# A change to a kernel

A Trainium2 kernel in raw Bass. Each change is traced through the code before it is run; then its result is given, and at the end why.

## The inputs

From the reference program:

~~~python
kernel_name = 'mk_dlrm_tower_d1_rec_r8_a581c6'
~~~

The reference program's inputs, by name, type and shape:

~~~text
r_dense_features: float32 [2048, 128]
ids: int32 [2048, 26]
tbl_0: float32 [1250, 128]
tbl_1: float32 [125000, 128]
tbl_2: float32 [12500, 128]
tbl_3: float32 [1250, 128]
tbl_4: float32 [1000, 128]
tbl_5: float32 [1250, 128]
tbl_6: float32 [1250, 128]
tbl_7: float32 [12500, 128]
tbl_8: float32 [1250, 128]
tbl_9: float32 [1000, 128]
tbl_10: float32 [1250, 128]
tbl_11: float32 [1000, 128]
tbl_12: float32 [1000, 128]
tbl_13: float32 [12500, 128]
tbl_14: float32 [1000, 128]
tbl_15: float32 [1250, 128]
tbl_16: float32 [1250, 128]
tbl_17: float32 [12500, 128]
tbl_18: float32 [12500, 128]
tbl_19: float32 [1250, 128]
tbl_20: float32 [1000, 128]
tbl_21: float32 [1000, 128]
tbl_22: float32 [1250, 128]
tbl_23: float32 [12500, 128]
tbl_24: float32 [12500, 128]
tbl_25: float32 [1000, 128]
W_top1: float32 [607, 512]
b_top1: float32 [512]
W_top2: float32 [512, 256]
b_top2: float32 [256]
W_top3: float32 [256, 1]
~~~

## The kernel

This version passes the check below. Parts that the changes do not touch are left out, as marked.

~~~python
from contextlib import ExitStack
import concourse.bass as bass
from concourse import mybir
BATCH, DIM = 2048, 128
ROWS = (1250, 125000, 12500, 1250, 1000, 1250, 1250, 12500, 1250, 1000, 1250, 1000, 1000, 12500, 1000, 1250,
        1250, 12500, 12500, 1250, 1000, 1000, 1250, 12500, 12500, 1000)
FIELDS = len(ROWS)
SHORT, LONG = 1000, 1250
LONGS = [f for f in range(FIELDS) if ROWS[f] == LONG][:1]
ONE_HOT = [f for f in range(FIELDS) if ROWS[f] == SHORT] + LONGS
GATHERED = [f for f in range(FIELDS) if f not in ONE_HOT]
PART_ROWS = 125
EVEN_ROWS = PART_ROWS // 16 * 16
VECTORS = FIELDS + 1
DENSE = VECTORS - 1
PAIRS = VECTORS * (VECTORS - 1) // 2
DELTAS = VECTORS // 2
TILE = 128
TILES = 2
CHUNK = TILES * TILE
CHUNKS = BATCH // CHUNK
ALL_TILES = CHUNKS * TILES
LAST = CHUNKS - 1
BANK = 512
QUADS = 4
STRIP = 32
PRODUCT_ROWS = STRIP * (QUADS - 1) + VECTORS
CHUNK_GROUPS = CHUNK // QUADS
STEP_GROUPS = 16
TILE_STEPS = TILE // QUADS // STEP_GROUPS
CHUNK_STEPS = TILES * TILE_STEPS
BATCH_SIZES = (4, 4, 4, 4, 1)
TILE_ROWS = len(GATHERED)
TILE_BATCHES = len(BATCH_SIZES)
assert sum(BATCH_SIZES) == TILE_ROWS
CHUNK_BATCHES = TILES * TILE_BATCHES
RING = TILES * TILE_ROWS
TILE_SLOTS = 3
PAIR = BANK // CHUNK
HOT = len(ONE_HOT)
HOT_PAIRS = -(-HOT // PAIR)
WIDTHS = [min(PAIR, HOT - PAIR * j) for j in range(HOT_PAIRS)]
PARTS = [ROWS[ONE_HOT[PAIR * j]] // PART_ROWS for j in range(HOT_PAIRS)]
FIRST_PART = [sum(WIDTHS[n] * PARTS[n] for n in range(j)) for j in range(HOT_PAIRS + 1)]
FIRST_MASK = [sum(PARTS[:j]) for j in range(HOT_PAIRS + 1)]
MASKS = FIRST_MASK[-1]
COPIED_PARTS = 2 * BANK // DIM
MASK_RING = 8
ID_RING = 5
BANKS = 4
assert CHUNK_STEPS == BANKS
KINDS = [ROWS[SHORT_] // PART_ROWS for SHORT_ in (ONE_HOT[0], ONE_HOT[-1])]
HIDDEN1, HIDDEN2 = 512, 256
PAIR_TILES = 3
PAIR_ROWS = PAIRS // PAIR_TILES
KTILES = PAIR_TILES + 1
MTILES1, MTILES2 = HIDDEN1 // 128, HIDDEN2 // 128
HALVES = 2
HALF = CHUNK // HALVES
HALF_GROUPS = CHUNK_GROUPS // HALVES
Y_ROWS = STRIP + 1
WRAP = VECTORS + DELTAS - 1
SLOT = QUADS * CHUNK_GROUPS
SLOTS = VECTORS * WRAP + (VECTORS + 1) * (VECTORS - 1) + 1
FIRST_SLOT = VECTORS * (WRAP - DELTAS)
QUAD_DMAS = 3
SCRATCH_DMAS = QUAD_DMAS * QUADS
def tile_batch(b):
    first = sum(BATCH_SIZES[:b])
    return range(first, first + BATCH_SIZES[b])
def batch_of_row(g):
    tile, v = divmod(g, TILE_ROWS)
    return tile * TILE_BATCHES + max(b for b in range(TILE_BATCHES) if tile_batch(b)[0] <= v)
def part_of(h, k):
    j, m = divmod(h, PAIR)
    return FIRST_PART[j] + m * PARTS[j] + k
def build(nc, dense, ids, ids_of_field, tables, w1, b1, w2, b2, w3, out):
    fp32, fp32r, int32 = mybir.dt.float32, mybir.dt.float32r, mybir.dt.int32
    ALU, ACT = mybir.AluOpType, mybir.ActivationFunctionType
    scratch = [nc.dram_tensor(f"scratch{n}", (SLOTS, QUADS, CHUNK_GROUPS), fp32, kind="Internal").ap()
               for n in range(2)]
    with ExitStack() as ctx:
        def sb(name, shape, dt=fp32):
            return ctx.enter_context(nc.sbuf_tensor(name, shape, dt))
        def ps(name, shape):
            return ctx.enter_context(nc.psum_tensor(name, shape, fp32))
        def sem(name):
            return ctx.enter_context(nc.semaphore(name))
        identity = sb("identity", [128, 128])
        row_of_int = sb("row_of_int", [128, sum(KINDS)], int32)
        ids_sb = sb("ids_sb", [TILE, ALL_TILES, FIELDS], int32)
        hot_ids = sb("hot_ids", [128, ID_RING, PAIR * CHUNK], int32)
        masks = sb("masks", [PART_ROWS, MASK_RING, PAIR * CHUNK], fp32r)
        high = sb("high", [PART_ROWS, FIRST_PART[-1], DIM], fp32r)
        low = sb("low", [PART_ROWS, FIRST_PART[-1], DIM], fp32r)
        rows = sb("rows", [TILE, RING, DIM])
        vectors = sb("vectors", [DIM, TILE_SLOTS * TILE, VECTORS])
        products = sb("products", [128, VECTORS, CHUNK_GROUPS])
        dense_sb = sb("dense_sb", [DIM, 2, CHUNK])
        features = sb("features", [128, KTILES, CHUNK])
        w1_sb = sb("w1_sb", [128, KTILES, HIDDEN1])
        w2_sb = sb("w2_sb", [128, MTILES1, HIDDEN2])
        w3_sb = sb("w3_sb", [128, MTILES2])
        b1_sb = sb("b1_sb", [128, MTILES1])
# ... lines 105 to 114 left out
        def stage(h):
            for place, hs in spare:
                if h in hs:
                    at = sum(PARTS[before // PAIR] for before in hs[:hs.index(h)]) * DIM
                    return place[:, at:at + PARTS[h // PAIR] * DIM].rearrange("p (k d) -> p k d", d=DIM)
        moved = ps("moved", [128, BANK])
        banks = ps("banks", [128, BANKS, BANK])
        mlp = ps("mlp", [128, 2, BANK])
        copied = mlp[:, :, :].rearrange("p a b -> p (a b)").rearrange("p (k d) -> p k d", d=DIM)
        row_of = ps("row_of", [128, BANK])
        ids_loaded = [sem(f"ids_loaded{n}") for n in range(2)]
        hot_ids_loaded = [sem(f"hot_ids_loaded{n}") for n in range(ID_RING)]
        dense_loaded = [sem(f"dense_loaded{n}") for n in range(2)]
        table_loaded = [sem(f"table_loaded{n}") for n in range(HOT)]
        weights_loaded = sem("weights_loaded")
        constants_made = sem("constants_made")
        rows_loaded = [sem(f"rows_loaded{b}") for b in range(CHUNK_BATCHES)]
        rows_numbered = sem("rows_numbered")
        high_made = sem("high_made")
        table_copied = sem("table_copied")
        low_made = sem("low_made")
        weights_summed = sem("weights_summed")
        mask_made = sem("mask_made")
        mask_used = sem("mask_used")
# ... lines 139 to 141 left out
        batch_ready = sem("batch_ready")
# ... lines 143 to 156 left out
        WEIGHTS = 7
        CONSTANTS = 4
        def of_tile(t):
            return t % TILE_SLOTS * TILE
        def of_chunk(c, v, count):
            first, second = of_tile(TILES * c), of_tile(TILES * c + 1)
            whole = vectors[:, first:first + 1, v:v + 1]
            return bass.AP(whole.tensor, whole.offset,
                           [list(whole.ap[0]), [1, count], [(second - first) * VECTORS, TILES], [VECTORS, TILE]])
# ... lines 166 to 179 left out
        def groups_of(half):
            return slice(half * HALF_GROUPS, (half + 1) * HALF_GROUPS)
        def samples_of(half):
            return slice(half * HALF, (half + 1) * HALF)
        block = ctx.enter_context(nc.Block())
        @block.sync
        def _(sp):
            def load_ids(n, tiles):
                sp.dma_start(ids_sb[:, tiles, :],
                             ids[tiles.start * TILE:tiles.stop * TILE, :].rearrange("(t p) f -> p t f", p=TILE))\
                    .then_inc(ids_loaded[n], 16)
            def load_table(h):
                table, parts = tables[ONE_HOT[h]], PARTS[h // PAIR]
                for p in (slice(0, EVEN_ROWS), slice(EVEN_ROWS, PART_ROWS)):
                    sp.dma_start(stage(h)[p, :, :],
                                 table[p.start * parts:p.stop * parts, :].rearrange("(p k) d -> p k d", k=parts))\
                        .then_inc(table_loaded[h], 16)
            def load_hot_ids(c, j):
                n = c * HOT_PAIRS + j
                if c >= CHUNKS:
                    return
                if n >= ID_RING:
                    c_, j_ = divmod(n - ID_RING, HOT_PAIRS)
                    sp.wait_ge(mask_made, c_ * MASKS + FIRST_MASK[j_ + 1])
                first, size = j * PAIR * CHUNK, WIDTHS[j] * CHUNK
                sp.dma_start(hot_ids[:, n % ID_RING, 0:size],
                             ids_of_field[c:c + 1, first:first + size].broadcast_to([128, size])).then_inc(hot_ids_loaded[n % ID_RING], 16)
            def load_dense(c):
                if c >= CHUNKS:
                    return
                if c >= 2:
                    sp.wait_ge(dense_kept, c - 1)
                sp.dma_start(dense_sb[:, c % 2, :], dense[c * DIM:(c + 1) * DIM, :]).then_inc(dense_loaded[c % 2], 16)
            def write_products(c):
                sp.wait_ge(step_kept, (c + 1) * CHUNK_STEPS)
                if c >= 2:
                    sp.wait_ge(pairs_loaded, 16 * (c - 1))
                for q in range(QUADS):
                    write_quad(sp, c, q, scratch_written)
            def load_pairs(c):
                sp.wait_ge(scratch_written, 16 * SCRATCH_DMAS * (c + 1))
                if c:
                    sp.wait_ge(first_ready, MTILES1 * c)
                sp.dma_start(features[0:PAIR_ROWS, 0:PAIR_TILES, :],
                             scratch[c % 2][FIRST_SLOT:FIRST_SLOT + PAIRS, :, :]
                             .rearrange("(k p) q g -> p k (q g)", p=PAIR_ROWS)).then_inc(pairs_loaded, 16)
            def store_y(c):
                if c < 0:
                    return
                sp.wait_ge(y_kept, c + 1)
                for half in range(HALVES):
                    first = c * CHUNK + half * HALF
                    sp.dma_start(out[first:first + HALF, :].rearrange("b o -> o b"),
                                 hidden2[half * STRIP:half * STRIP + 1, 1, 0:HALF]).then_inc(out_written, 16)
            def write_last(half):
                sp.wait_ge(step_kept, LAST * CHUNK_STEPS + (half + 1) * TILE_STEPS)
                if half == 0:
                    sp.wait_ge(pairs_loaded, 16 * (LAST - 1))
                for q in range(QUADS if half == 0 else QUADS // 2):
                    write_quad(sp, LAST, q, scratch_written, half)
            def load_last(half):
                if half:
                    sp.wait_ge(scratch_written, 16 * (SCRATCH_DMAS * (LAST + 2) - QUADS // 2 * QUAD_DMAS))
                    sp.wait_ge(last_written, 16 * QUADS // 2 * QUAD_DMAS)
                else:
                    sp.wait_ge(scratch_written, 16 * SCRATCH_DMAS * (LAST + 1))
                    sp.wait_ge(first_ready, MTILES1 * LAST)
                sp.dma_start(features[0:PAIR_ROWS, 0:PAIR_TILES, samples_of(half)],
                             scratch[LAST % 2][FIRST_SLOT:FIRST_SLOT + PAIRS, :, :]
                             .rearrange("(k p) q g -> p k (q g)", p=PAIR_ROWS)[:, :, samples_of(half)])\
                    .then_inc(half_loaded[half], 16)
            def store_last(half):
                first = LAST * CHUNK + half * HALF
                sp.wait_ge(y_kept, LAST + half + 1)
                sp.dma_start(out[first:first + HALF, :].rearrange("b o -> o b"),
                             hidden2[0:1, 1, samples_of(half)]).then_inc(out_written, 16)
# ... lines 256 to 274 left out
            load_dense(1)
            sp.wait_ge(low_made, HOT)
            sp.wait_ge(mask_used, MASKS + 1)
            for into, source in (
                (w1_sb[0:PAIR_ROWS, 0:PAIR_TILES, :], w1[0:PAIRS, :].rearrange("(k p) n -> p k n", p=PAIR_ROWS)),
                (w1_sb[:, PAIR_TILES, :], w1[PAIRS:PAIRS + DIM, :]),
                (w1_again, w1[PAIRS + DIM:PAIRS + 2 * DIM, :]),
                (w2_sb[:, :, :], w2.rearrange("(k p) n -> p k n", p=128)),
                (w3_sb[:, :], w3),
                (b1_sb[:, :], b1),
                (b2_sb[:, :], b2),
            ):
                sp.dma_start(into, source).then_inc(weights_loaded, 16)
            def chunk(i):
                write_products(i - 1)
                load_pairs(i - 1)
                load_hot_ids(i + 1, 0)
                load_hot_ids(i + 1, 1)
                load_dense(i + 1)
                store_y(i - 2)
                load_hot_ids(i + 1, 2)
                load_hot_ids(i + 1, 3)
                load_hot_ids(i + 1, 4)
            for i in range(1, CHUNKS):
# ... lines 299 to 305 left out
            store_last(1)
            sp.wait_ge(out_written, 16 * HALVES * CHUNKS)
        @block.gpsimd
        def _(pool):
            nc.gpsimd.memset(identity[:, :], 0.0).then_inc(constants_made, 1)
            for n, parts in enumerate(KINDS):
                first = sum(KINDS[:n])
                nc.gpsimd.iota(row_of_int[:, first:first + parts], pattern=[[1, parts]], base=0,
                               channel_multiplier=parts)\
                    .then_inc(constants_made, 1)
            pool.wait_ge(constants_made, CONSTANTS - 1)
            nc.gpsimd.affine_select(out=identity[:, :], in_=identity[:, :], compare_op=ALU.not_equal, fill=1.0,
                                    base=0, pattern=[[-1, 128]], channel_multiplier=1).then_inc(constants_made, 1)
            def gather(tile, b):
                last = tile * TILE_ROWS + tile_batch(b)[-1]
                if last >= RING:
                    pool.wait_ge(batch_ready, batch_of_row(last - RING) + 1)
                for v in tile_batch(b):
                    f = GATHERED[v]
                    pool.indirect_dma_start(
                        rows[:, (tile * TILE_ROWS + v) % RING, :], None, tables[f][:, :],
                        bass.IndirectOffsetOnAxis(ap=ids_sb[:, tile, f:f + 1], axis=0),
                    ).then_inc(rows_loaded[tile % TILES * TILE_BATCHES + b], 16)
            for tile in range(ALL_TILES):
                if tile == 0:
                    pool.wait_ge(ids_loaded[0], 16)
                if tile == TILES:
                    pool.wait_ge(ids_loaded[1], 16)
                for b in range(TILE_BATCHES):
                    gather(tile, b)
        @block.tensor
        def _(pe):
            def turn(t, b):
                if t >= ALL_TILES:
                    return
                n = t * TILE_BATCHES + b
                batch = tile_batch(b)
                pe.wait_ge(rows_loaded[t % TILES * TILE_BATCHES + b], (t // TILES + 1) * 16 * len(batch))
                if n:
                    pe.wait_ge(batch_kept, n)
                for m, v in enumerate(batch):
                    last = nc.tensor.transpose(moved[:, m * TILE:(m + 1) * TILE],
                                               rows[:, (t * TILE_ROWS + v) % RING, :], identity[:, :])
                last.then_inc(batch_ready, 1)
            def look_up(c, j):
                if c == 0:
                    pe.wait_ge(low_made, PAIR * j + WIDTHS[j])
                elif j < BANKS:
                    pe.wait_ge(step_kept, (c - 1) * CHUNK_STEPS + j + 1)
                if j >= BANKS:
                    pe.wait_ge(pair_kept, c * HOT_PAIRS + j - BANKS + 1)
                for k in range(PARTS[j]):
                    mask = c * MASKS + FIRST_MASK[j] + k
                    pe.wait_ge(mask_made, mask + 1)
                    for m in range(WIDTHS[j]):
                        for part in (high, low):
                            last = nc.tensor.matmul(banks[:, j % BANKS, m * CHUNK:(m + 1) * CHUNK], part[:, part_of(j * PAIR + m, k), :],
                                                    masks[:, mask % MASK_RING, m * CHUNK:(m + 1) * CHUNK],
                                                    start=(part is high and m == 0 and k == 0),
                                                    stop=(part is low and m == WIDTHS[j] - 1 and k == PARTS[j] - 1))
                    last.then_inc(mask_used, 1)
            def multiply(c, s):
                if s == 0:
                    pe.wait_ge(batch_kept, c * CHUNK_BATCHES + TILE_BATCHES)
                    pe.wait_ge(pair_kept, (c + 1) * HOT_PAIRS)
                    pe.wait_ge(dense_placed, c + 1)
                if s == TILE_STEPS:
                    pe.wait_ge(batch_kept, (c + 1) * CHUNK_BATCHES)
                t, of_step = divmod(s, TILE_STEPS)
                for g in range(STEP_GROUPS):
                    at = of_tile(c * TILES + t) + (of_step * STEP_GROUPS + g) * QUADS
                    for q in range(QUADS):
                        one = vectors[:, at + q, :]
                        to = q * STRIP
                        last = nc.tensor.matmul(banks[to:to + VECTORS, s, g * VECTORS:(g + 1) * VECTORS],
                                                one, one, start=True, stop=True, tile_position=(0, to))
                last.then_inc(step_ready, 1)
            def first_layer(c, m):
                if c < 0:
# ... lines 385 to 395 left out
                for k in range(KTILES):
                    height = PAIR_ROWS if k < PAIR_TILES else DIM
                    last = nc.tensor.matmul(mlp[:, m % 2, 0:CHUNK], w1_sb[0:height, k, m * 128:(m + 1) * 128],
                                            features[0:height, k, :], start=(k == 0), stop=(k == KTILES - 1))
                last.then_inc(first_ready, 1)
            def second_layer(c, m):
                if c < 0:
                    return
                if m == 0:
                    pe.wait_ge(first_kept, MTILES1 * (c + 1))
                for k in range(MTILES1):
                    last = nc.tensor.matmul(mlp[:, m, 0:CHUNK], w2_sb[:, k, m * 128:(m + 1) * 128], hidden1[:, k, :],
                                            start=(k == 0), stop=(k == MTILES1 - 1))
                last.then_inc(second_ready, 1)
            def last_layer(c):
                if c < 0:
                    return
                for m in range(MTILES2):
                    pe.wait_ge(second_kept, MTILES2 * c + m + 1)
                    for half in range(HALVES):
                        to = half * STRIP
                        last = nc.tensor.matmul(mlp[to:to + 1, 0, 0:HALF], w3_sb[:, m:m + 1],
                                                hidden2[:, m, :].rearrange("d (q g) -> d q g", q=QUADS)[:, :, groups_of(half)],
                                                start=(m == 0), stop=(m == MTILES2 - 1),
                                                tile_position=(0, to))
                last.then_inc(y_ready, 1)
            def first_of_half(half, m, ks):
                place = banks[:, m % 2, 0:HALF] if half == 0 else \
                    (mlp[:, 0, 0:HALF], mlp[:, 1, 0:HALF], row_of[:, 0:HALF], banks[:, 0, 0:HALF])[m]
                if half == 0 and m == 0:
                    pe.wait_ge(half_loaded[0], 16)
                    pe.wait_ge(dense_kept, CHUNKS)
                    pe.wait_ge(step_kept, LAST * CHUNK_STEPS + TILE_STEPS)
                if half == 0 and m >= 2:
# ... lines 430 to 432 left out
                if half and m == 2:
                    pe.wait_ge(mask_made, CHUNKS * MASKS)
                if half and PAIR_TILES not in ks:
                    pe.wait_ge(half_loaded[1], 16)
# ... lines 437 to 441 left out
                if PAIR_TILES - 1 in ks:
                    last.then_inc(first_ready, 1)
            def second_of_half(half):
                firsts = MTILES1 * (LAST + half)
                pe.wait_ge(step_kept, CHUNKS * CHUNK_STEPS)
                if half:
                    pe.wait_ge(second_kept, MTILES2 * CHUNKS)
                for k in range(MTILES1):
                    pe.wait_ge(first_kept, firsts + k + 1)
# ... lines 451 to 456 left out
            def last_of_half(half):
                if half:
                    pe.wait_ge(y_kept, CHUNKS)
                pe.wait_ge(second_kept, MTILES2 * (CHUNKS + half))
                for m in range(MTILES2):
                    last = nc.tensor.matmul(moved[0:1, 0:HALF], w3_sb[:, m:m + 1],
                                            hidden2[:, m, samples_of(half)],
                                            start=(m == 0), stop=(m == MTILES2 - 1))
                last.then_inc(y_ready, 1)
# ... lines 466 to 504 left out
            def second_chunk():
                turn(2, 0)
                look_up(1, 1)
                turn(2, 1)
                look_up(1, 2)
                turn(2, 2)
                look_up(1, 3)
                turn(2, 3)
                look_up(1, 4)
                turn(2, 4)
                end_of_chunk(1)
            def chunk(i):
                a = TILES * i
                turn(a, 0)
                look_up(i, 1)
                last_layer(i - 2)
                turn(a, 1)
                look_up(i, 2)
                turn(a, 2)
                look_up(i, 3)
                turn(a, 3)
                look_up(i, 4)
                turn(a, 4)
                end_of_chunk(i)
            def end_of_chunk(i):
                b = TILES * i + 1
                first_layer(i - 1, 0)
                multiply(i, 0)
                turn(b, 0)
                first_layer(i - 1, 1)
                multiply(i, 1)
                turn(b, 1)
                first_layer(i - 1, 2)
                turn(b, 2)
                first_layer(i - 1, 3)
                turn(b, 3)
                second_layer(i - 1, 0)
                turn(b, 4)
                if i < LAST:
                    second_layer(i - 1, 1)
                    multiply(i, 2)
                    look_up(i + 1, 0)
                    multiply(i, 3)
# ... lines 548 to 554 left out
        def _(dve):
            def split(h):
                dve.wait_ge(high_made, h + 1)
                dve.wait_ge(table_copied, h + 1)
                for first, last, whole in ((0, COPIED_PARTS, copied), (COPIED_PARTS, PARTS[h // PAIR], stage(h))):
                    if first < last:
                        p = slice(part_of(h, first), part_of(h, last))
                        done = nc.vector.tensor_tensor(low[:, p, :], whole[0:PART_ROWS, first:last, :],
                                                       high[:, p, :].bitcast(fp32), ALU.subtract)
                done.then_inc(low_made, 1)
            def make_masks(c, j, ks=None):
                n = c * HOT_PAIRS + j
                dve.wait_ge(hot_ids_loaded[n % ID_RING], 16 * (n // ID_RING + 1))
                for k in ks or range(PARTS[j]):
                    mask = c * MASKS + FIRST_MASK[j] + k
                    if mask >= MASK_RING:
                        dve.wait_ge(mask_used, mask + 1 - MASK_RING)
                    row = sum(KINDS[:KINDS.index(PARTS[j])]) + k
                    size = WIDTHS[j] * CHUNK
                    nc.vector.tensor_tensor(masks[:, mask % MASK_RING, 0:size],
                                            hot_ids[0:PART_ROWS, n % ID_RING, 0:size],
                                            row_of[0:PART_ROWS, row:row + 1].broadcast_to([PART_ROWS, size]),
                                            ALU.is_equal).then_inc(mask_made, 1)
            def place_dense(c):
                if c >= 1:
                    dve.wait_ge(step_ready, (TILES * c - 1) * TILE_STEPS)
                dve.wait_ge(dense_loaded[c % 2], 16 * (c // 2 + 1))
                nc.vector.tensor_copy(of_chunk(c, DENSE, 1),
                                      dense_sb[:, c % 2, :].rearrange("d (v t s) -> d v t s", v=1, t=TILES))\
                    .then_inc(dense_placed, 1)
            def keep_step(c, s):
                first = s * STEP_GROUPS
                dve.wait_ge(step_ready, c * CHUNK_STEPS + s + 1)
                nc.vector.tensor_copy(
                    products[0:PRODUCT_ROWS, ::-1, first:first + STEP_GROUPS].rearrange("p x g -> p g x"),
                    banks[0:PRODUCT_ROWS, s, 0:STEP_GROUPS * VECTORS]
                    .rearrange("p (g x) -> p g x", g=STEP_GROUPS)).then_inc(step_kept, 1)
            def keep_second():
                dve.wait_ge(second_ready, MTILES2 * LAST)
                dve.wait_ge(out_written, 16 * HALVES * (LAST - 1))
                nc.vector.tensor_scalar(hidden2[:, 1, :], mlp[:, 1, 0:CHUNK], b2_sb[:, 1:2], 0.0,
                                        ALU.add, ALU.max).then_inc(second_kept, 1)
            def keep_y():
                dve.wait_ge(y_ready, LAST)
                nc.vector.tensor_copy(
                    hidden2[0:Y_ROWS, 1, 0:HALF].rearrange("o (g q) -> o q g", q=QUADS),
                    mlp[0:Y_ROWS, 0, 0:HALF].rearrange("o (q g) -> o q g", q=QUADS)).then_inc(y_kept, 1)
            def first_of_half(m):
                dve.wait_ge(first_ready, MTILES1 * LAST + m + 1)
                nc.vector.tensor_scalar(hidden1[:, m, samples_of(0)], banks[:, m % 2, 0:HALF], b1_sb[:, m:m + 1], 0.0,
                                        ALU.add, ALU.max).then_inc(first_kept, 1)
            def end():
                keep_second()
# ... lines 608 to 613 left out
                for m in range(MTILES2):
                    if m == MTILES2 - 1:
                        dve.wait_ge(out_written, 16 * HALVES * LAST)
                    dve.wait_ge(second_ready, MTILES2 * LAST + m + 1)
                    nc.vector.tensor_scalar(hidden2[:, m, samples_of(0)], banks[:, MTILES2 + m, 0:HALF],
                                            b2_sb[:, m:m + 1], 0.0, ALU.add, ALU.max).then_inc(second_kept, 1)
                dve.wait_ge(y_ready, CHUNKS)
                nc.vector.tensor_copy(
                    hidden2[0:1, 1, samples_of(0)].rearrange("o (g q) -> o q g", q=QUADS),
                    moved[0:1, 0:HALF].rearrange("o (q g) -> o q g", q=QUADS)).then_inc(y_kept, 1)
                m = MTILES2 - 1
                dve.wait_ge(second_ready, MTILES2 * CHUNKS + m + 1)
                nc.vector.tensor_scalar(hidden2[:, m, samples_of(1)], banks[:, MTILES2 + m, 0:HALF], b2_sb[:, m:m + 1],
                                        0.0, ALU.add, ALU.max).then_inc(second_kept, 1)
            def keep_dense(c):
                if c:
                    dve.wait_ge(first_ready, MTILES1 * c)
                else:
                    dve.wait_ge(low_made, HOT)
                dve.wait_ge(dense_loaded[c % 2], 16 * (c // 2 + 1))
                halves = 1 if c < LAST else HALVES
                nc.vector.tensor_copy(features[:, PAIR_TILES, :].rearrange("d (h q g) -> d h q g", h=halves, q=QUADS),
                                      dense_sb[:, c % 2, :].rearrange("d (h g q) -> d h q g", h=halves, q=QUADS))\
                    .then_inc(dense_kept, 1)
            dve.wait_ge(constants_made, CONSTANTS)
            nc.vector.tensor_copy(row_of[:, 0:sum(KINDS)], row_of_int[:, :]).then_inc(rows_numbered, 1)
            dve.wait_ge(rows_numbered, 1)
            make_masks(0, 0)
            split(0)
# ... lines 643 to 646 left out
                split(PAIR * j + 1)
                make_masks(0, j, range(4, PARTS[j]))
                split(PAIR * j + 2)
            make_masks(0, HOT_PAIRS - 1)
            place_dense(0)
            def sum_weights():
                dve.wait_ge(weights_loaded, 16 * WEIGHTS)
                nc.vector.tensor_tensor(w1_sb[:, PAIR_TILES, :], w1_sb[:, PAIR_TILES, :], w1_again[:, :],
                                        ALU.add).then_inc(weights_summed, 1)
            for i in range(1, CHUNKS):
                make_masks(i, 0)
                place_dense(i)
                make_masks(i, 1)
                keep_dense(i - 1)
                for j in range(2, HOT_PAIRS):
                    if i == 1 and j == HOT_PAIRS - 1:
                        sum_weights()
                    make_masks(i, j)
            keep_dense(CHUNKS - 1)
            end()
        @block.scalar
        def _(act):
            def round_table(h):
                act.wait_ge(table_loaded[h], 32)
                p = slice(part_of(h, 0), part_of(h, PARTS[h // PAIR]))
                nc.scalar.activation(high[:, p, :], stage(h)[0:PART_ROWS, :, :], ACT.Copy).then_inc(high_made, 1)
            def copy_table(h):
                act.wait_ge(table_loaded[h], 32)
                if h:
                    act.wait_ge(low_made, h)
                nc.scalar.activation(copied[0:PART_ROWS, :, :], stage(h)[0:PART_ROWS, 0:COPIED_PARTS, :], ACT.Copy)\
                    .then_inc(table_copied, 1)
            def keep_pair(c, j):
                if j == 0 and c >= 1:
                    act.wait_ge(step_ready, (TILES * c - 1) * TILE_STEPS)
                act.wait_ge(mask_used, c * MASKS + FIRST_MASK[j + 1])
                nc.scalar.activation(of_chunk(c, TILE_ROWS + j * PAIR, WIDTHS[j]),
                                     banks[:, j % BANKS, 0:WIDTHS[j] * CHUNK]
                                     .rearrange("d (v t s) -> d v t s", v=WIDTHS[j], t=TILES), ACT.Copy)\
                    .then_inc(pair_kept, 1)
            def keep_batch(t, b):
                if t >= ALL_TILES:
                    return
                n = t * TILE_BATCHES + b
                batch = tile_batch(b)
                at = of_tile(t)
                if b == 0 and t == TILE_SLOTS - 1:
                    act.wait_ge(low_made, HOT)
                if b == 0 and t >= TILE_SLOTS:
                    act.wait_ge(step_ready, (t - TILE_SLOTS + 1) * TILE_STEPS)
                act.wait_ge(batch_ready, n + 1)
                nc.scalar.activation(
                    vectors[:, at:at + TILE, batch[0]:batch[-1] + 1].rearrange("d s v -> d v s"),
                    moved[:, 0:len(batch) * TILE].rearrange("d (v s) -> d v s", s=TILE), ACT.Copy)\
                    .then_inc(batch_kept, 1)
            def keep_step(c, s):
                n = c * CHUNK_STEPS + s
                first = s * STEP_GROUPS
                if n == 0:
                    act.wait_ge(low_made, HOT)
                if s == 0 and c:
                    act.wait_ge(scratch_written, 16 * SCRATCH_DMAS * c)
                act.wait_ge(step_ready, n + 1)
                nc.scalar.activation(
                    products[0:PRODUCT_ROWS, ::-1, first:first + STEP_GROUPS].rearrange("p x g -> p g x"),
                    banks[0:PRODUCT_ROWS, s, 0:STEP_GROUPS * VECTORS]
                    .rearrange("p (g x) -> p g x", g=STEP_GROUPS),
                    ACT.Copy).then_inc(step_kept, 1)
            def keep_first(c, m):
                if c < 0:
                    return
                if m == 0 and c:
                    act.wait_ge(second_ready, MTILES2 * c)
                if m == 0 and c == 0:
                    act.wait_ge(weights_loaded, 16 * WEIGHTS)
                act.wait_ge(first_ready, MTILES1 * c + m + 1)
                nc.scalar.activation(hidden1[:, m, :], mlp[:, m % 2, 0:CHUNK], ACT.Relu, bias=b1_sb[:, m:m + 1])\
                    .then_inc(first_kept, 1)
            def keep_second(c, m):
                if c < 0:
                    return
                if m == 0:
                    if c == 0:
                        act.wait_ge(weights_summed, 1)
                    else:
                        act.wait_ge(out_written, 16 * HALVES * c)
                act.wait_ge(second_ready, MTILES2 * c + m + 1)
                nc.scalar.activation(hidden2[:, m, :], mlp[:, m, 0:CHUNK], ACT.Relu, bias=b2_sb[:, m:m + 1])\
                    .then_inc(second_kept, 1)
            def keep_y(c):
                if c < 0:
                    return
                act.wait_ge(y_ready, c + 1)
                nc.scalar.activation(
                    hidden2[0:Y_ROWS, 1, 0:HALF].rearrange("o (g q) -> o q g", q=QUADS),
                    mlp[0:Y_ROWS, 0, 0:HALF].rearrange("o (q g) -> o q g", q=QUADS), ACT.Copy).then_inc(y_kept, 1)
            def keep_last():
                firsts = MTILES1 * CHUNKS
                samples = samples_of(1)
                places = (mlp[:, 0, 0:HALF], mlp[:, 1, 0:HALF], row_of[:, 0:HALF], banks[:, 0, 0:HALF])
                for m in range(MTILES1):
                    act.wait_ge(first_ready, firsts + m + 1)
                    nc.scalar.activation(hidden1[:, m, samples], places[m], ACT.Relu,
                                         bias=b1_sb[:, m:m + 1]).then_inc(first_kept, 1)
                act.wait_ge(second_ready, MTILES2 * CHUNKS + 1)
                nc.scalar.activation(hidden2[:, 0, samples], banks[:, MTILES2, 0:HALF], ACT.Relu,
                                     bias=b2_sb[:, 0:1]).then_inc(second_kept, 1)
                act.wait_ge(y_ready, CHUNKS + 1)
                nc.scalar.activation(
                    hidden2[0:1, 1, samples].rearrange("o (g q) -> o q g", q=QUADS),
                    moved[0:1, 0:HALF].rearrange("o (q g) -> o q g", q=QUADS), ACT.Copy).then_inc(y_kept, 1)
            def first_chunk():
                copy_table(0)
# ... lines 760 to 796 left out
            def second_chunk():
                keep_batch(2, 0)
                keep_pair(1, 1)
                keep_batch(2, 1)
                keep_pair(1, 2)
                keep_batch(2, 2)
                keep_pair(1, 3)
                keep_batch(2, 3)
                keep_pair(1, 4)
                keep_batch(2, 4)
                end_of_chunk(1)
            def chunk(i):
                a = TILES * i
                keep_batch(a, 0)
                keep_pair(i, 1)
                keep_y(i - 2)
                keep_batch(a, 1)
                keep_pair(i, 2)
                keep_batch(a, 2)
                keep_pair(i, 3)
                keep_batch(a, 3)
                keep_pair(i, 4)
                keep_batch(a, 4)
                end_of_chunk(i)
            def end_of_chunk(i):
                b = TILES * i + 1
                keep_first(i - 1, 0)
                keep_step(i, 0)
                keep_batch(b, 0)
                keep_first(i - 1, 1)
                keep_step(i, 1)
                keep_batch(b, 1)
                keep_first(i - 1, 2)
                keep_batch(b, 2)
                keep_first(i - 1, 3)
                keep_batch(b, 3)
                keep_second(i - 1, 0)
                if i < LAST:
                    keep_batch(b, 4)
                    keep_second(i - 1, 1)
                    keep_step(i, 2)
                    keep_pair(i + 1, 0)
                    keep_step(i, 3)
# ... lines 840 to 844 left out
            keep_step(LAST, 2)
            act.wait_ge(step_kept, CHUNKS * CHUNK_STEPS)
            for q in range(QUADS // 2, QUADS):
                write_quad(act, LAST, q, last_written, 1)
            keep_last()
def _w1_order():
    at = {}
    for a in range(VECTORS):
        for b in range(a + 1, VECTORS):
            at[a, b] = DIM + len(at)
    reference = [f + 1 for f in GATHERED + ONE_HOT] + [0]
    order = []
    for delta in range(DELTAS, 0, -1):
        for i in range(VECTORS):
            a, b = reference[i], reference[(i + delta) % VECTORS]
            order.append(at[min(a, b), max(a, b)])
    return order + list(range(DIM)) + list(range(DIM + PAIRS, DIM + PAIRS + DIM))
def kernel(**inputs):
    import numpy as _np
    import concourse.bacc as _bacc
# ... lines 865 to 867 left out
    arrays = {}
    def declare(name, a):
        arrays[f"in_{name}_dram"] = _np.ascontiguousarray(a)
        return nc.dram_tensor(f"in_{name}_dram", a.shape, _mybir.dt.from_np(a.dtype), kind="ExternalInput").ap()
    def chunk_by_chunk(a):
        return a.reshape(CHUNKS, CHUNK, -1).transpose(0, 2, 1)
    dense = declare("dense", chunk_by_chunk(_np.asarray(inputs["r_dense_features"])).reshape(CHUNKS * DIM, CHUNK))
    ids = declare("ids", inputs["ids"])
    ids_of_field = declare("ids_of_field",
                           chunk_by_chunk(_np.asarray(inputs["ids"])[:, ONE_HOT]).reshape(CHUNKS, -1))
    tables = [declare(f"tbl_{f}", inputs[f"tbl_{f}"]) for f in range(FIELDS)]
    w1 = declare("w1", _np.asarray(inputs["W_top1"])[_w1_order()])
    def columns(name):
        return declare(name, _np.asarray(inputs[name]).reshape(-1, 128).T)
    rest = [columns("b_top1"), declare("W_top2", inputs["W_top2"]), columns("b_top2"), columns("W_top3")]
    out = nc.dram_tensor("out_0_dram", (BATCH, 1), _mybir.dt.float32, kind="ExternalOutput").ap()
    build(nc, dense, ids, ids_of_field, tables, w1, *rest, out)
    r = _run(nc, [arrays], core_ids=[0])
    return r.results[0]["out_0_dram"]
~~~

## The check

Each version is built for the chip and then run in the instruction-level simulator with its race detector on. The run must end, and the outputs must be finite and agree with the reference within bounds. A version can fail by a data race, a semaphore race, a deadlock, NaN or inf, wrong values, a read of memory that it has not written, or a refusal by the build. The simulator fills memory that was never written with NaN and refuses most reads of bytes that still belong to an earlier tile.

## Change 1, to the kernel above

~~~diff
--- before.py
+++ after.py
@@ -7,8 +7,9 @@
 FIELDS = len(ROWS)
 SHORT, LONG = 1000, 1250
 LONGS = [f for f in range(FIELDS) if ROWS[f] == LONG][:1]
+SWUNG = [f for f in range(FIELDS) if ROWS[f] == LONG][1]
 ONE_HOT = [f for f in range(FIELDS) if ROWS[f] == SHORT] + LONGS
-GATHERED = [f for f in range(FIELDS) if f not in ONE_HOT]
+GATHERED = [f for f in range(FIELDS) if f not in ONE_HOT and f != SWUNG] + [SWUNG]
 PART_ROWS = 125
 EVEN_ROWS = PART_ROWS // 16 * 16
 VECTORS = FIELDS + 1
@@ -34,6 +35,10 @@
 TILE_BATCHES = len(BATCH_SIZES)
 assert sum(BATCH_SIZES) == TILE_ROWS
 CHUNK_BATCHES = TILES * TILE_BATCHES
+SWING = 6
+SWUNG_SIZES = (4, 4, 4, 3, 1)
+assert sum(SWUNG_SIZES) == TILE_ROWS - 1
+LONG_AT = TILE_ROWS - 1
 RING = TILES * TILE_ROWS
 TILE_SLOTS = 3
 PAIR = BANK // CHUNK
@@ -42,6 +47,7 @@
 WIDTHS = [min(PAIR, HOT - PAIR * j) for j in range(HOT_PAIRS)]
 PARTS = [ROWS[ONE_HOT[PAIR * j]] // PART_ROWS for j in range(HOT_PAIRS)]
 FIRST_PART = [sum(WIDTHS[n] * PARTS[n] for n in range(j)) for j in range(HOT_PAIRS + 1)]
+KEPT_PARTS = FIRST_PART[-1] + PARTS[-1]
 FIRST_MASK = [sum(PARTS[:j]) for j in range(HOT_PAIRS + 1)]
 MASKS = FIRST_MASK[-1]
 COPIED_PARTS = 2 * BANK // DIM
@@ -65,12 +71,20 @@
 FIRST_SLOT = VECTORS * (WRAP - DELTAS)
 QUAD_DMAS = 3
 SCRATCH_DMAS = QUAD_DMAS * QUADS
-def tile_batch(b):
-    first = sum(BATCH_SIZES[:b])
-    return range(first, first + BATCH_SIZES[b])
-def batch_of_row(g):
-    tile, v = divmod(g, TILE_ROWS)
-    return tile * TILE_BATCHES + max(b for b in range(TILE_BATCHES) if tile_batch(b)[0] <= v)
+def tile_batch(t, b):
+    sizes = BATCH_SIZES if t < TILES * SWING else SWUNG_SIZES
+    first = sum(sizes[:b])
+    return range(first, first + sizes[b])
+def batch_of_row(t, v):
+    return t * TILE_BATCHES + max(b for b in range(TILE_BATCHES) if tile_batch(t, b)[0] <= v)
+def rows_up_to(t, b):
+    return sum(len(tile_batch(n, b)) for n in range(t % TILES, t + 1, TILES))
+def place_of_row(v):
+    return v + 1 if v == LONG_AT else v
+def width(c, j):
+    return PAIR if j == HOT_PAIRS - 1 and c >= SWING else WIDTHS[j]
+def place_of_pair(j):
+    return LONG_AT if j == HOT_PAIRS - 1 else TILE_ROWS + 1 + j * PAIR
 def part_of(h, k):
     j, m = divmod(h, PAIR)
     return FIRST_PART[j] + m * PARTS[j] + k
@@ -91,8 +105,9 @@
         ids_sb = sb("ids_sb", [TILE, ALL_TILES, FIELDS], int32)
         hot_ids = sb("hot_ids", [128, ID_RING, PAIR * CHUNK], int32)
         masks = sb("masks", [PART_ROWS, MASK_RING, PAIR * CHUNK], fp32r)
-        high = sb("high", [PART_ROWS, FIRST_PART[-1], DIM], fp32r)
-        low = sb("low", [PART_ROWS, FIRST_PART[-1], DIM], fp32r)
+        high = sb("high", [PART_ROWS, KEPT_PARTS, DIM], fp32r)
+        low = sb("low", [PART_ROWS, KEPT_PARTS, DIM], fp32r)
+        swung = sb("swung", [128, PARTS[-1], DIM])
         rows = sb("rows", [TILE, RING, DIM])
         vectors = sb("vectors", [DIM, TILE_SLOTS * TILE, VECTORS])
         products = sb("products", [128, VECTORS, CHUNK_GROUPS])
@@ -126,6 +141,9 @@
         hot_ids_loaded = [sem(f"hot_ids_loaded{n}") for n in range(ID_RING)]
         dense_loaded = [sem(f"dense_loaded{n}") for n in range(2)]
         table_loaded = [sem(f"table_loaded{n}") for n in range(HOT)]
+        swung_loaded = sem("swung_loaded")
+        swung_high_made = sem("swung_high_made")
+        swung_low_made = sem("swung_low_made")
         weights_loaded = sem("weights_loaded")
         constants_made = sem("constants_made")
         rows_loaded = [sem(f"rows_loaded{b}") for b in range(CHUNK_BATCHES)]
@@ -201,7 +219,7 @@
                 if n >= ID_RING:
                     c_, j_ = divmod(n - ID_RING, HOT_PAIRS)
                     sp.wait_ge(mask_made, c_ * MASKS + FIRST_MASK[j_ + 1])
-                first, size = j * PAIR * CHUNK, WIDTHS[j] * CHUNK
+                first, size = j * PAIR * CHUNK, width(c, j) * CHUNK
                 sp.dma_start(hot_ids[:, n % ID_RING, 0:size],
                              ids_of_field[c:c + 1, first:first + size].broadcast_to([128, size])).then_inc(hot_ids_loaded[n % ID_RING], 16)
             def load_dense(c):
@@ -285,7 +303,15 @@
                 (b2_sb[:, :], b2),
             ):
                 sp.dma_start(into, source).then_inc(weights_loaded, 16)
+            def load_swung():
+                table, parts = tables[SWUNG], PARTS[-1]
+                for p in (slice(0, EVEN_ROWS), slice(EVEN_ROWS, PART_ROWS)):
+                    sp.dma_start(swung[p, :, :],
+                                 table[p.start * parts:p.stop * parts, :].rearrange("(p k) d -> p k d", k=parts))\
+                        .then_inc(swung_loaded, 16)
             def chunk(i):
+                if i == 3:
+                    load_swung()
                 write_products(i - 1)
                 load_pairs(i - 1)
                 load_hot_ids(i + 1, 0)
@@ -317,10 +343,9 @@
             nc.gpsimd.affine_select(out=identity[:, :], in_=identity[:, :], compare_op=ALU.not_equal, fill=1.0,
                                     base=0, pattern=[[-1, 128]], channel_multiplier=1).then_inc(constants_made, 1)
             def gather(tile, b):
-                last = tile * TILE_ROWS + tile_batch(b)[-1]
-                if last >= RING:
-                    pool.wait_ge(batch_ready, batch_of_row(last - RING) + 1)
-                for v in tile_batch(b):
+                if tile >= TILES:
+                    pool.wait_ge(batch_ready, batch_of_row(tile - TILES, tile_batch(tile, b)[-1]) + 1)
+                for v in tile_batch(tile, b):
                     f = GATHERED[v]
                     pool.indirect_dma_start(
                         rows[:, (tile * TILE_ROWS + v) % RING, :], None, tables[f][:, :],
@@ -339,8 +364,8 @@
                 if t >= ALL_TILES:
                     return
                 n = t * TILE_BATCHES + b
-                batch = tile_batch(b)
-                pe.wait_ge(rows_loaded[t % TILES * TILE_BATCHES + b], (t // TILES + 1) * 16 * len(batch))
+                batch = tile_batch(t, b)
+                pe.wait_ge(rows_loaded[t % TILES * TILE_BATCHES + b], 16 * rows_up_to(t, b))
                 if n:
                     pe.wait_ge(batch_kept, n)
                 for m, v in enumerate(batch):
@@ -354,15 +379,17 @@
                     pe.wait_ge(step_kept, (c - 1) * CHUNK_STEPS + j + 1)
                 if j >= BANKS:
                     pe.wait_ge(pair_kept, c * HOT_PAIRS + j - BANKS + 1)
+                if width(c, j) > WIDTHS[j]:
+                    pe.wait_ge(swung_low_made, 1)
                 for k in range(PARTS[j]):
                     mask = c * MASKS + FIRST_MASK[j] + k
                     pe.wait_ge(mask_made, mask + 1)
-                    for m in range(WIDTHS[j]):
+                    for m in range(width(c, j)):
                         for part in (high, low):
                             last = nc.tensor.matmul(banks[:, j % BANKS, m * CHUNK:(m + 1) * CHUNK], part[:, part_of(j * PAIR + m, k), :],
                                                     masks[:, mask % MASK_RING, m * CHUNK:(m + 1) * CHUNK],
                                                     start=(part is high and m == 0 and k == 0),
-                                                    stop=(part is low and m == WIDTHS[j] - 1 and k == PARTS[j] - 1))
+                                                    stop=(part is low and m == width(c, j) - 1 and k == PARTS[j] - 1))
                     last.then_inc(mask_used, 1)
             def multiply(c, s):
                 if s == 0:
@@ -570,7 +597,7 @@
                     if mask >= MASK_RING:
                         dve.wait_ge(mask_used, mask + 1 - MASK_RING)
                     row = sum(KINDS[:KINDS.index(PARTS[j])]) + k
-                    size = WIDTHS[j] * CHUNK
+                    size = width(c, j) * CHUNK
                     nc.vector.tensor_tensor(masks[:, mask % MASK_RING, 0:size],
                                             hot_ids[0:PART_ROWS, n % ID_RING, 0:size],
                                             row_of[0:PART_ROWS, row:row + 1].broadcast_to([PART_ROWS, size]),
@@ -653,7 +680,14 @@
                 dve.wait_ge(weights_loaded, 16 * WEIGHTS)
                 nc.vector.tensor_tensor(w1_sb[:, PAIR_TILES, :], w1_sb[:, PAIR_TILES, :], w1_again[:, :],
                                         ALU.add).then_inc(weights_summed, 1)
+            def split_swung():
+                dve.wait_ge(swung_high_made, 1)
+                p = slice(FIRST_PART[-1], KEPT_PARTS)
+                nc.vector.tensor_tensor(low[:, p, :], swung[0:PART_ROWS, :, :], high[:, p, :].bitcast(fp32),
+                                        ALU.subtract).then_inc(swung_low_made, 1)
             for i in range(1, CHUNKS):
+                if i == 5:
+                    split_swung()
                 make_masks(i, 0)
                 place_dense(i)
                 make_masks(i, 1)
@@ -680,23 +714,23 @@
                 if j == 0 and c >= 1:
                     act.wait_ge(step_ready, (TILES * c - 1) * TILE_STEPS)
                 act.wait_ge(mask_used, c * MASKS + FIRST_MASK[j + 1])
-                nc.scalar.activation(of_chunk(c, TILE_ROWS + j * PAIR, WIDTHS[j]),
-                                     banks[:, j % BANKS, 0:WIDTHS[j] * CHUNK]
-                                     .rearrange("d (v t s) -> d v t s", v=WIDTHS[j], t=TILES), ACT.Copy)\
+                nc.scalar.activation(of_chunk(c, place_of_pair(j), width(c, j)),
+                                     banks[:, j % BANKS, 0:width(c, j) * CHUNK]
+                                     .rearrange("d (v t s) -> d v t s", v=width(c, j), t=TILES), ACT.Copy)\
                     .then_inc(pair_kept, 1)
             def keep_batch(t, b):
                 if t >= ALL_TILES:
                     return
                 n = t * TILE_BATCHES + b
-                batch = tile_batch(b)
-                at = of_tile(t)
+                batch = tile_batch(t, b)
+                first, at = place_of_row(batch[0]), of_tile(t)
                 if b == 0 and t == TILE_SLOTS - 1:
                     act.wait_ge(low_made, HOT)
                 if b == 0 and t >= TILE_SLOTS:
                     act.wait_ge(step_ready, (t - TILE_SLOTS + 1) * TILE_STEPS)
                 act.wait_ge(batch_ready, n + 1)
                 nc.scalar.activation(
-                    vectors[:, at:at + TILE, batch[0]:batch[-1] + 1].rearrange("d s v -> d v s"),
+                    vectors[:, at:at + TILE, first:first + len(batch)].rearrange("d s v -> d v s"),
                     moved[:, 0:len(batch) * TILE].rearrange("d (v s) -> d v s", s=TILE), ACT.Copy)\
                     .then_inc(batch_kept, 1)
             def keep_step(c, s):
@@ -805,9 +839,15 @@
                 keep_pair(1, 4)
                 keep_batch(2, 4)
                 end_of_chunk(1)
+            def round_swung():
+                act.wait_ge(swung_loaded, 32)
+                p = slice(FIRST_PART[-1], KEPT_PARTS)
+                nc.scalar.activation(high[:, p, :], swung[0:PART_ROWS, :, :], ACT.Copy).then_inc(swung_high_made, 1)
             def chunk(i):
                 a = TILES * i
                 keep_batch(a, 0)
+                if i == 4:
+                    round_swung()
                 keep_pair(i, 1)
                 keep_y(i - 2)
                 keep_batch(a, 1)
@@ -852,7 +892,7 @@
     for a in range(VECTORS):
         for b in range(a + 1, VECTORS):
             at[a, b] = DIM + len(at)
-    reference = [f + 1 for f in GATHERED + ONE_HOT] + [0]
+    reference = [f + 1 for f in GATHERED[:LONG_AT] + LONGS + [SWUNG] + ONE_HOT[:-1]] + [0]
     order = []
     for delta in range(DELTAS, 0, -1):
         for i in range(VECTORS):
@@ -874,7 +914,7 @@
     dense = declare("dense", chunk_by_chunk(_np.asarray(inputs["r_dense_features"])).reshape(CHUNKS * DIM, CHUNK))
     ids = declare("ids", inputs["ids"])
     ids_of_field = declare("ids_of_field",
-                           chunk_by_chunk(_np.asarray(inputs["ids"])[:, ONE_HOT]).reshape(CHUNKS, -1))
+                           chunk_by_chunk(_np.asarray(inputs["ids"])[:, ONE_HOT + [SWUNG]]).reshape(CHUNKS, -1))
     tables = [declare(f"tbl_{f}", inputs[f"tbl_{f}"]) for f in range(FIELDS)]
     w1 = declare("w1", _np.asarray(inputs["W_top1"])[_w1_order()])
     def columns(name):
~~~

### Trace

1. The hunks in order.
   - Constants: `SWUNG`, and `GATHERED` with `SWUNG` moved last.
   - `SWING`, `SWUNG_SIZES`, `LONG_AT` and `KEPT_PARTS`.
   - Helpers: `tile_batch(t, b)`, `batch_of_row(t, v)`, `rows_up_to`, `place_of_row`, `width`, `place_of_pair`.
   - SBUF: `high` and `low` grow, `swung` is new. Three new semaphores.
   - SP: `load_hot_ids` size, and `load_swung` at i == 3.
   - Pool: `gather` wait and row range.
   - PE: `turn` wait count, `look_up` width and a wait on `swung_low_made`.
   - DVE: mask width, `split_swung` at i == 5.
   - ACT: `keep_pair` and `keep_batch` places, `round_swung` at i == 4.
   - Host: `_w1_order` and `ids_of_field` columns.

2. Constants by hand. Fields with 1000 rows are 4, 9, 11, 12, 14, 20, 21, 25, and `LONGS` is [0], so HOT = 9. `SWUNG` = 3 and TILE_ROWS = 17. PARTS = [8,8,8,8,10], FIRST_PART = [0,16,32,48,64,74], KEPT_PARTS = 84, MASKS = 42. `SWUNG_SIZES` sums to 16, so both asserts hold.

3. Does SBUF still hold everything? Bytes per partition:
   - identity 512, row_of_int 72, ids_sb 1664, hot_ids 10240, masks 16384: 28872.
   - high and low 43008 each, swung 5120: 120008.
   - rows 17408, vectors 41472, products 6912, dense_sb 2048, features 4096: 191944.
   - w1_sb 8192, w2_sb 4096, w3/b1/b2 32: 204264.
   - `hidden1` 4096 and `hidden2` 2048, inferred from their use: 210408.

   The Trainium skill (SBUF) gives about 208 KiB usable. That leaves about 2,400. The declaration of `w1_again` is left out; even as a separate 2048 bytes it would fit. No refusal follows from the printed lines.

4. Vector places. Gathered rows 0..15 go to 0..15. Row 16 (field 3) goes to `place_of_row(16)` = 17. The long pair goes to 16 with width 1, or to 16 and 17 with width 2. Short pairs go to 18, 20, 22, 24, ending at 25; dense is 26. `_w1_order` lists `GATHERED[:16]`, field 0, field 3, the eight short fields, then 0, which is the same order. All 27 places are written in every chunk, whichever side of SWING it is on.

5. Ids and masks for chunk 6, j = 4. `first` = 2048 and size = 512, ending at 2560 = 10 fields × 256, which is the new column count. The mask compares with row p*10 + k, and `swung` is loaded as "(p k) d" with 10 parts. `part_of(9, k)` = 74 + k, up to 83. Shapes and values agree.

6. PSUM in `look_up(6, 4)`. Bank 0 is filled to 512 fp32, exactly 2 KiB. `start` is set only for m == 0, k == 0, high. The Trainium skill (PSUM) says that clears the bits of the whole bank, so the first m == 1 matmul overwrites and later ones add. The wait `pair_kept` ≥ c*5 + 1 frees bank 0 first.

7. The swung table's chain. SP posts 32 from two DMAs, ACT waits for 32 before `round_swung`, DVE waits `swung_high_made`, and PE waits `swung_low_made` before `look_up(6, 4)`. Could DVE at i == 5 hold ACT up? `round_swung` follows only `keep_batch(8, 0)` in chunk 4, whose needs are met without DVE's chunk 5. No cycle arises. Both operands of `split_swung` start at partition 0, and parts 74..83 have no earlier reader.

8. Row counts in `turn`. For t = 12, b = 3, `rows_up_to` = 6*4 + 3 = 27, so the wait is 432. For t = 10, b = 4 it is 6, so 96; for t = 12, b = 4 it is 7, so 112. The totals match what is issued.

9. Row slots in `gather`. Tile 12, row 15 uses slot 15, last read by `turn(10, 3)`. The gather waits on `batch_of_row(10, 15)` = 10*5 + 3, plus 1: `batch_ready` ≥ 54. The overwritten data row is therefore safe.

10. Is the semaphore also safe? Before the change every tile used the same sizes, so the wait for the last row of batch b named batch b of tile - 2. The same wait then also guaranteed that PE had passed its previous wait on `rows_loaded[t % 2 * 5 + b]`. At the swing:
    - Tile 10, b = 4 gathers row 16, raising `rows_loaded[4]` from 80 to 96. PE waits for 96 in `turn(10, 4)`.
    - Tile 12, b = 4 gathers row 15, raising the same `rows_loaded[4]` by 16, towards 112.
    - Its guard is 54, the end of `turn(10, 3)`. Having passed `turn(10, 4)` would need 55.

11. Does another wait supply 55? Pool's earlier waits are tile 12, b = 0..3, giving 51..54, and tile 11's, which name tile 9. After `turn(a, 3)`, PE runs `look_up(5, 4)`, ten masks long, and only then `turn(a, 4)`. Pool can issue the tile 12 gather during that time. Pool's code has no wait on `rows_loaded` or on the tile 10 gather of row 16.

12. Does queue order save it? The Trainium skill (DMA) says that nothing orders DMAs across the 16 engines, and that two DMAs in flight sharing one semaphore can satisfy the earlier wait with the later one's increments. So 96 can be reached with some engines of row 16 of tile 10 still pending. The wait in `turn(10, 4)` can be met by different increments.

13. Other places of the same kind. Tile 13, b = 4 waits on `batch_of_row(11, 15)` = batch 3, so `turn(11, 4)` is exposed too. Tiles 12 and 13, b = 3 name batch 3 and are ordered. Tiles 14 and 15 see swung sizes two tiles back, row 15 giving batch 4, and are ordered again. The fault sits only at the swing.

14. Weighing. Space, places, weight order, PSUM flags and the new table's chain hold in the printed lines. What remains is a missing order between the tile 12 increment on `rows_loaded[4]` and PE's wait for 96. It is absent on every schedule, though the values may well come out right. A stale row 16 would be the data side of the same gap. The forecast is a semaphore race.

Verdict before the run: it fails with a semaphore race (chance of passing: 6 in 100).

### Result

The version failed with a semaphore race.

~~~text
SemaphoreRace: PE (I-4141) waits for semaphore $127 rows_loaded4 >= 96, which can be met by Pool (I-957) (incremented it to 96) and also by Pool (I-1066) (incremented it to 112): on hardware the wait may pass after either.
~~~

## Trying a fix

Steps 10 to 13 find it: PE's `rows_loaded4 >= 96` is the wait in `turn(10, 4)`; Pool (I-957) fits tile 10's row 16 (to 96), Pool (I-1066) tile 12's row 15 (to 112). Batch `b` of two tiles back orders semaphore and slots; tile 13 is mended too.

~~~diff
--- before.py
+++ after.py
@@ -345,5 +345,5 @@
             def gather(tile, b):
                 if tile >= TILES:
-                    pool.wait_ge(batch_ready, batch_of_row(tile - TILES, tile_batch(tile, b)[-1]) + 1)
+                    pool.wait_ge(batch_ready, (tile - TILES) * TILE_BATCHES + b + 1)
                 for v in tile_batch(tile, b):
                     f = GATHERED[v]
~~~

For tile 12, b = 4 the guard becomes 55, which `turn(10, 4)` posts after its wait for 96; tile 13 gets 60. Swung batches end at rows 3, 7, 11, 14, 15, held by old batches 0, 1, 2, 3, 3, so batch `b` also covers every slot. Other guards keep their values. `turn(10, 4)` needs only gathers already issued, so no cycle arises. The main risk is a fault in later chunks that the stop hid. Chance of passing: 90 in 100.

The patched version passed the check.

The pass confirms, for the simulator, that the guard of 55 for `gather(12, 4)` orders the two increments; the patched version was not run on a chip. It cures the fault. Only the guards of tiles 12 and 13 at b = 4 change. Their gathers can no longer be issued before `turn(10, 4)` and `turn(11, 4)` signal, which gives up an overlap. `batch_of_row` is left unused.

## Why change 1 failed

An increment that a wait did not count is safe when it is ordered after that wait, or after the increments that the wait counted. Issue order on Pool gives neither, because the 16 engines finish independently. Before change 1 equal batches made the row wait also the semaphore wait. A chip could let PE transpose row 16 of tile 10 before it has fully landed; this was not run.

The trace in hindsight. Steps 10 to 12 decided it, and they hold. The pass settles, for the simulator, the doubts about space, vector places, mask widths and the swung table's chain. Step 3's conclusion rested on the inferred `hidden1` and `hidden2` and on the left-out `w1_again`. Step 13's second instance, `gather(13, 4)` guarded by 59 where `turn(11, 4)` gives 60, was not named by the message; the patched version waits for 60 there, so it no longer has it.

To carry over. When a change regroups DMAs that share a reused semaphore, check that each new increment waits for the consumer's previous wait on that same semaphore, or for the increments which that wait counted, not merely for the last reader of the buffer slot.
